# A change to a kernel

A Trainium2 kernel in raw Bass. Each change is traced through the code before it is run; then its result is given, and at the end why.

## The inputs

From the reference program:

~~~python
kernel_name = 'mk_gnn_resnorm_d4_gnn_r16_52c12a'
~~~

The reference program's inputs, by name, type and shape:

~~~text
x: float32 [6250, 32]
src: int32 [200000]
dst: int32 [200000]
edge_attr_16: float32 [200000, 16]
edge_attr_2: float32 [200000, 2]
edge_attr_32: float32 [200000, 32]
L0_gnn_eps: float32 [1]
L1_gnn_beta: float32 [1]
L2_gnn_weight: float32 [25, 32, 32]
L2_gnn_root_weight: float32 [32, 32]
L2_gnn_bias: float32 [32]
L3_gnn_edge_W: float32 [5, 16, 8]
L3_gnn_edge_b: float32 [5, 8]
L3_gnn_pre_W: float32 [5, 4, 24, 8]
L3_gnn_pre_b: float32 [5, 4, 8]
L3_gnn_post_W: float32 [5, 4, 32, 8]
L3_gnn_post_b: float32 [5, 4, 8]
L3_gnn_lin_W: float32 [5, 32, 32]
L3_gnn_lin_b: float32 [5, 32]
~~~

## The kernel

This version passes the check below. Parts that the changes do not touch are left out, as marked.

~~~python
from contextlib import ExitStack
import concourse.bass as bass
from concourse import mybir
F32 = mybir.dt.float32
I32 = mybir.dt.int32
BF16 = mybir.dt.bfloat16
F16 = mybir.dt.float16
ALU = mybir.AluOpType
ACT = mybir.ActivationFunctionType
AXX = mybir.AxisListType.X
NN = 6250
NC = 49
NP = 128 * NC
E = 200000
J = 1568
NE = 128 * J
C = 56
NCH = J // C
H = 14
NG = J // H
GR = 7
NGR = NC // GR
# ... lines 23 to 29 stand in the diff
C1 = 28
N1 = J // C1
class Chain:
    def __init__(self, sem):
        self.sem, self.n = sem, 0
    def up(self, instruction):
        self.n += 1
        return self.n
class Named:
    def __init__(self, make, tag, names, ended=()):
        self.sems, self.base = {}, {}
        free = list(ended)
        for n in names.split():
            self.sems[n], self.base[n] = free.pop(0) if free else (make(f"{tag}_{n}"), 0)
    def __getitem__(self, name):
        return self.sems[name]
    def at(self, name, value):
        return self.sems[name], self.base[name] + value
    def over(self, **ended):
        return [(self.sems[n], self.base[n] + v) for n, v in ended.items()]
def program(nc, x, src, dst, ea16, ea2, ea32, eps, beta, w2, root2, bias2,
            eW, eb, pW, pb, poW, pob, lW, lb, out):
    ctx = ExitStack()
    with ctx:
        ctx.enter_context(nc.allow_non_contiguous_dma(reason="small weights, flags and index rows"))
        def sem(name):
            return ctx.enter_context(nc.semaphore(name))
        def dram(name, shape, dt=F32):
            return nc.dram_tensor(name, shape, dt, kind="Internal").ap()
        def sb(st, name, shape, dt=F32):
            return st.enter_context(nc.sbuf_tensor(name, shape, dt))
# ... lines 61 to 65 left out
        AT = dram("AT", [16 * J, 128])
# ... lines 67 to 74 left out
        W1 = dram("W1", [NE + 16, 34])
        W2 = dram("W2", [NE + 16, 32])
        W3 = dram("W3", [NE + 16, 64])
# ... lines 78 to 84 stand in the diff
        iot = sb(ctx, "iot", [128, 128], BF16)
        ioti = sb(ctx, "ioti", [128, 128], I32)
        iotp = sb(ctx, "iotp", [128, 1])
# ... lines 88 to 104 left out
        cs = sb(ctx, "cnts", [128, NC])
# ... lines 106 to 113 left out
        ramp = sb(ctx, "ramp", [128, PG])
        bigs = sb(ctx, "bigs", [128, 2])
        class Ones:
            def __init__(self, st_, tag, full):
                self.AL = [sb(st_, tag + f"AL{i}", [128, H, 128], BF16) for i in range(2)]
                self.AH = [sb(st_, tag + f"AH{i}", [128, H, NC], BF16) for i in range(2)]
                self.ex = sb(st_, tag + "ex", [128, NC + 1])
# ... lines 121 to 129 stand in the diff
            o_pl = sb(ph, "opl", [128, 1], I32)
            o_kf = sb(ph, "okf", [128, J])
            o_pf = sb(ph, "opf", [128, 1])
            o_vi = sb(ph, "ovi", [128, J])
            o_vs = sb(ph, "ovs", [128, 2])
        with ExitStack() as ph:
            a_pos = sb(ph, "posd", [128, J], I32)
            with ExitStack() as ph2:
                a_Ki = sb(ph2, "aKi", [128, J], I32)
                a_lo = sb(ph2, "alo", [128, J])
                a_lob = sb(ph2, "alob", [128, J], BF16)
                a_hib = sb(ph2, "ahib", [128, J], BF16)
                AO_ = Ones(ph2, "a", True)
# ... lines 143 to 157 left out
        stb = sb(ctx, "stb", [128, 4, NC])
# ... lines 159 to 164 left out
        CO = sb(ctx, "co", [128, 5, 32])
        rc = sb(ctx, "rc", [128, NC])
        has = sb(ctx, "has", [128, NC])
# ... lines 168 to 174 stand in the diff
        lobd = sb(l0, "lobd", [128, J], BF16)
        hibd = sb(l0, "hibd", [128, J], BF16)
        BD = Ones(l0, "bd", False)
        G0 = [sb(l0, f"l0g{i}", [128, C, 32]) for i in range(2)]
        with ExitStack() as ph:
            k_ki = sb(ph, "ki", [128, J], I32)
            k_kf = sb(ph, "kf", [128, J])
            k_lo = sb(ph, "klo", [128, J])
            k_q = sb(ph, "kq", [128, J])
            k_pli = sb(ph, "pli", [128, 1], I32)
# ... lines 185 to 191 stand in the diff
                self.wn = sb(st_, tag + "wn", [64, 128])
                self.cn = sb(st_, tag + "cn", [64, 128])
                self.row = sb(st_, tag + "row", [128, 64])
                self.row2 = sb(st_, tag + "row2", [128, 64])
        with ExitStack() as ph:
# ... lines 197 to 200 left out
            F0 = Fix(ph, "f0")
        l0.close()
        with ExitStack() as ph:
# ... lines 204 to 210 left out
            M1 = sb(ph, "l1m", [128, J + 1])
            ev = sb(ph, "l1e", [128, C1])
# ... lines 213 to 247 left out
        with ExitStack() as ph:
# ... lines 249 to 262 left out
            on = sb(ph, "l2n", [128, C1, 2])
            O2 = [sb(ph, f"l2o{i}", [128, C1, 32]) for i in range(2)]
# ... lines 265 to 291 stand in the diff
        s_pads, s_zeroed = sem("pad_rows_stored"), sem("starts_zeroed")
        od = Named(sem, "order", "vec keys sum")
        met, met_sort = sem("all_met"), sem("all_met_in_sort")
        RANK = ("split oh used cnted base first p_oh at m1 hist cs csr lk red lb0 lb1 rows_t rows_c rows_w0 rows_w1")
        ra, rb, rd = Named(sem, "sorted", RANK), Named(sem, "bysrc", RANK), Named(sem, "bydst", "oh used cnted base first")
        def ranked(r):
            return r.over(split=1, oh=NG, used=NG, cnted=2, base=1, first=1, p_oh=NG, at=NG, m1=NG, hist=J + 1, cs=J,
                          csr=J, lk=NG, red=2 * NG, lb0=8 * NG, lb1=8 * NG, rows_t=13, rows_c=13, rows_w0=112,
                          rows_w1=96)
        sk = Named(sem, "sortkeys", "keys vec")
        so = Named(sem, "reorder", "pl0 pl1 packed ql0 ql1 unpacked qs0 qs1", ranked(ra))
        ss = Named(sem, "scattered", "sc0 sc1")
        sg = Named(sem, "seg", "vec keys pe pt out")
        sh = Named(sem, "segsrc", "vec keys pe pt out", sg.over(vec=2, keys=32, pe=1, pt=2, out=1))
        s_srcs, s_xin = sem("srcs_here"), sem("x_here")
        vec = sem("vector_chain")
        f_ = Named(sem, "fix", "row lastT carry carryT new back")
        ngs = [sem(f"node_rows_{g}") for g in range(NGR)]
        s_np = sem("node_places")
        ln = Named(sem, "norm", "var root")
        z0 = Named(sem, "l0", "g0 g1 e0 e1 added relu mask scan lay o0 o1")
        z1 = Named(sem, "l1", "sq root tab hat tabd hatd g0 g1 g2 k0 starts s0 s1 fill score ev em prod scan o0 o1 "
                              "cells celld sent0 sent1 row lastT fa fea fb feb carry carryT ma mea fixed")
        w3 = Named(sem, "w3", "zero loaded mm made", rd.over(oh=NG, used=NG, cnted=2, base=1))
# ... lines 316 to 322 stand in the diff
                   + z1.over(root=2, tab=2, hat=1, tabd=16, hatd=16, s0=16 * 28, s1=16 * 28, fill=N1, score=2 * N1,
                             ev=N1, em=N1, prod=N1, scan=N1, o0=16 * 28, o1=16 * 28, cells=16, celld=512,
# ... lines 325 to 345 left out
        def consts_v(e, vc):
# ... lines 347 to 354 left out
            vc.up(e.tensor_copy(iotP, ioti[:, :]).then_inc(vec, 1))
# ... lines 356 to 398 left out
            e.tensor_copy(o_kf[:, :], o_ki[:, :]).then_inc(od["vec"], 1)
            e.tensor_copy(o_pf[:, :], o_pl[:, :]).then_inc(od["vec"], 1)
            e.wait_ge(od["vec"], 3)
            e.tensor_tensor(o_vi[:, 1:J], o_kf[:, 1:J], o_kf[:, 0:J - 1], ALU.is_lt).then_inc(od["vec"], 1)
            e.tensor_tensor(o_vi[:, 0:1], o_kf[:, 0:1], o_pf[:, :], ALU.is_lt).then_inc(od["vec"], 1)
            e.wait_ge(od["vec"], 5)
            e.tensor_reduce(o_vs[:, 0:1], o_vi[:, :], AXX, ALU.add).then_inc(od["vec"], 1)
            e.memset(o_vs[:, 1:2], 1.0).then_inc(od["vec"], 1)
            e.wait_ge(od["sum"], 1)
            e.tensor_scalar(flag[:, :], ps[0][0:1, 0:1], 1.0, None, ALU.min).then_inc(od["vec"], 1)
# ... lines 409 to 411 left out
        def split_key_v(e, vc, Kf, rk, ti, lo, lob, hib, signal):
            a = vc.up(e.tensor_scalar(ti[:, :], Kf[:, :], 1.0 / 49, 0.5 / 49, ALU.mult, ALU.add).then_inc(vc.sem, 1))
            e.wait_ge(vc.sem, a)
            a = vc.up(e.tensor_copy(lo[:, :], ti[:, :]).then_inc(vc.sem, 1))
            e.wait_ge(vc.sem, a)
            a = vc.up(e.scalar_tensor_tensor(out=rk[:, :], in0=lo[:, :], scalar=-49.0, in1=Kf[:, :],
                                             op0=ALU.mult, op1=ALU.add).then_inc(vc.sem, 1))
            e.wait_ge(vc.sem, a)
            a = vc.up(e.tensor_scalar(Kf[:, :], rk[:, :], 0.0, None, ALU.is_lt).then_inc(vc.sem, 1))
            e.wait_ge(vc.sem, a)
            vc.up(e.tensor_tensor(lo[:, :], lo[:, :], Kf[:, :], ALU.subtract).then_inc(vc.sem, 1))
            a = vc.up(e.scalar_tensor_tensor(out=hib[:, :], in0=Kf[:, :], scalar=49.0, in1=rk[:, :],
                                             op0=ALU.mult, op1=ALU.add).then_inc(vc.sem, 1))
            e.wait_ge(vc.sem, a)
            e.tensor_copy(lob[:, :], lo[:, :]).then_inc(signal, 1)
        def rows_t(e, r, lo, ready=1):
            e.wait_ge(r["split"], ready)
            for i in range(13):
                w = min(128, J - 128 * i)
                if i >= 2:
                    e.wait_ge(r["rows_c"], i - 1)
                e.transpose(ps[i % 2][0:w, 0:128], lo[:, 128 * i:128 * i + w], ident[:, :]).then_inc(r["rows_t"], 1)
# ... lines 434 to 445 left out
        def one_hots_v(e, b, g, lob, hib, signal):
# ... lines 447 to 449 left out
            e.tensor_tensor(b.AL[s][:, :, :], iotP[:, None, :].to_broadcast([128, H, 128]),
                            lob[:, g * H:(g + 1) * H, None].to_broadcast([128, H, 128]),
                            ALU.is_equal).then_inc(signal, 1)
        def histogram_v(e, vc, r, b, lob, hib, cnt_t, first_t, bank, bank2):
# ... lines 454 to 459 left out
            e.wait_ge(r["used"], NG)
            e.tensor_copy(cnt_t[:, :], ps[bank][:, 0:NC]).then_inc(r["cnted"], 1)
# ... lines 462 to 471 left out
        def histogram_t(e, r, b, bank, bank2):
            for g in range(NG):
                s = g % 2
                e.wait_ge(r["oh"], g + 1)
                for j in range(H):
                    i = e.matmul(ps[bank][:, 0:NC], b.AL[s][:, j, :], b.AH[s][:, j, :],
                                 start=(g == 0 and j == 0), stop=(g == NG - 1 and j == H - 1))
                i.then_inc(r["used"], 1)
                if g < NG - 1:
                    yield
# ... lines 482 to 488 stand in the diff
                for k in range(2):
                    bk = lbanks[2 * s + k]
                    a = vc.up(e.tensor_tensor(b.pr[:, :, :], ps[bk][:, 0:7 * NC].rearrange("p (a b) -> p a b", a=7),
                                              b.AH[s][:, 7 * k:7 * k + 7, :], ALU.mult).then_inc(vc.sem, 1))
                    e.wait_ge(vc.sem, a)
                    with nc.allow_low_precision(reason="integers under 2**24"):
                        e.tensor_reduce(pos[:, g * H + 7 * k:g * H + 7 * k + 7], b.pr[:, :, :], AXX,
                                        ALU.add).then_inc(r["red"], 1)
                    e.wait_ge(r["red"], 2 * g + k + 1)
            for g in range(NG):
                s = g % 2
                one_hots_v(e, b, g, lob, hib, r["p_oh"])
# ... lines 501 to 511 stand in the diff
            sums(NG - 1)
        def places_t(e, r, b, first_t, bank, lbanks):
            e.wait_ge(r["first"], 1)
            e.matmul(ps[bank][:, 0:NC], ident[:, :], first_t[:, :], start=True, stop=False,
                     skip_group_check=True).then_inc(r["hist"], 1)
            for g in range(NG):
                s = g % 2
                e.wait_ge(r["p_oh"], g + 1)
                for j in range(H):
                    i = g * H + j
                    bk = lbanks[2 * s + j // 7]
                    o = NC * (j % 7)
                    e.wait_ge(r["cs"], i + 1)
                    e.matmul(ps[bank][:, 0:NC], b.AL[s][:, j, :], b.AH[s][:, j, :], start=False, stop=False,
                             skip_group_check=True).then_inc(r["hist"], 1)
                    if j == 0:
# ... lines 528 to 534 stand in the diff
                    m = e.matmul(ps[bk][:, o:o + NC], b.M1[s][:, j, :], b.AH[s][:, j, :], start=False, stop=True,
                                 skip_group_check=True)
                m.then_inc(r["lk"], 1)
                yield
        def places_s(e, r, b, bank):
            for g in range(NG):
# ... lines 541 to 549 stand in the diff
                s = g % 2
                if g == 0:
                    e.wait_ge(r["rows_w0"], 16 * 7)
                    e.wait_ge(r["rows_w1"], 16 * 6)
                if g >= 2:
                    e.wait_ge(r["m1"], g - 1)
                e.dma_start(b.LB[s][:, :, :], KT[g * H:(g + 1) * H, :].rearrange("(o j) p -> o j p", o=1)
                            .to_broadcast([128, H, 128])).then_inc(r[f"lb{s}"], 16)
                yield
        def run(steps):
            for _ in steps:
                pass
# ... lines 562 to 565 left out
        def sort_v(e):
            vc = Chain(sk["vec"])
            e.wait_ge(*sk.at("keys", 16))
            a = vc.up(e.tensor_copy(a_Kf[:, :], a_Ki[:, :]).then_inc(vc.sem, 1))
            e.wait_ge(vc.sem, a)
# ... lines 571 to 577 stand in the diff
                e.wait_ge(*so.at(f"pl{s}", 16 * 5 * (c // 2 + 1)))
                if c >= 2:
# ... lines 580 to 598 left out
        def sort_t(e):
# ... lines 600 to 602 left out
            e.wait_ge(ra["lk"], NG)
            meet_sort(e, 0)
            meet_sort(e, 1)
        def sort_s(e):
            rows_s(e, ra, a_ktb)
            run(places_s(e, ra, AO_, 2))
            e.wait_ge(ra["cs"], J)
# ... lines 610 to 714 left out
        def dst_segments_sp(e):
            e.dma_start(k_ki[:, :], dkeys).then_inc(sg["keys"], 16)
# ... lines 717 to 719 left out
        def dst_segments_v(e, vc):
            e.memset(k_pli[:, :], -1).then_inc(sg["vec"], 1)
            e.wait_ge(*sg.at("keys", 32))
            vc.up(e.tensor_copy(k_kf[:, :], k_ki[:, :]).then_inc(vec, 1))
            vc.up(e.tensor_copy(k_plf[:, :], k_pli[:, :]).then_inc(vec, 1))
            a = vc.up(e.tensor_copy(k0i[:, :], k_ki[:, 0:1]).then_inc(vec, 1))
            e.wait_ge(vec, a)
            segments_v(e, vc, sg, k_kf, k_plf, m01, mneg, pe, feq, contT, wT, k_q, segf)
            e.wait_ge(*sg.at("out", 1))
            split_key_v(e, vc, k_kf, k_q, k_ki, k_lo, lobd, hibd, sg["vec"])
            e.wait_ge(*sg.at("vec", 2))
# ... lines 731 to 737 stand in the diff
        def node_view(t):
            return t.rearrange("(p c) f -> p c f", p=128)
        def layernorm_v(e, vc, y, o, c0, c1, k, signal):
# ... lines 741 to 758 left out
            e.tensor_tensor(ov, yv, var[:, :, None].to_broadcast([128, n, 32]), ALU.mult).then_inc(signal, 1)
# ... lines 760 to 767 left out
        def fix_g_row(e, F, table, width, feq_t, k):
            e.indirect_dma_start(F.row[:, 0:width], None, table,
                                 bass.IndirectOffsetOnAxis(ap=feq_t[:, 0:1], axis=0)).then_inc(f_["row"], 16)
        def fix_g_back(e, F, table, width, feq_t, k):
            e.wait_ge(f_["new"], k + 1)
            e.indirect_dma_start(table, bass.IndirectOffsetOnAxis(ap=feq_t[:, 0:1], axis=0),
                                 F.row2[:, 0:width], None).then_inc(f_["back"], 16)
            e.wait_ge(f_["back"], 16 * (k + 1))
        def fix_t(e, F, lastcol, width, k):
            e.transpose(ps[6][0:width, 0:128], lastcol, ident[:, :]).then_inc(f_["lastT"], 1)
            e.wait_ge(f_["carry"], k + 1)
            e.transpose(ps[7][:, 0:width], F.cTr[0:width, :], ident[0:width, 0:width]).then_inc(f_["carryT"], 1)
        def fix_v(e, vc, F, width, kind, cT, wTt, k):
            b = vc.up(e.tensor_scalar(F.wn[:, :], wTt[:, :], -1.0, BIG, ALU.add, ALU.mult).then_inc(vec, 1))
            b = vc.up(e.tensor_scalar(F.cn[:, :], cT[:, :], -1.0, BIG, ALU.add, ALU.mult).then_inc(vec, 1))
            m = vc.up(e.memset(F.cTr[:, :], 0.0).then_inc(vec, 1))
            e.wait_ge(f_["lastT"], k + 1)
            a = vc.up(e.tensor_copy(F.eT[0:width, :], ps[6][0:width, 0:128]).then_inc(vec, 1))
            e.wait_ge(vec, a)
            for f0, f1, mx in kind:
                if mx:
                    m = vc.up(e.memset(F.cTr[f0:f1, 0:1], -BIG).then_inc(vec, 1))
# ... lines 790 to 794 left out
                c = vc.up(e.tensor_tensor(F.cTr[f0:f1, 1:128], F.sT[f0:f1, 0:127],
                                          (F.cn if mx else cT)[f0:f1, 1:128],
# ... lines 797 to 800 left out
            e.wait_ge(f_["row"], 16 * (k + 1))
            for f0, f1, mx in kind:
                c = vc.up(e.tensor_tensor(F.row2[:, f0:f1], F.row[:, f0:f1], ps[7][:, f0:f1],
                                          ALU.max if mx else ALU.add).then_inc(vec, 1))
            e.wait_ge(vec, c)
# ... lines 806 to 812 stand in the diff
        def rank_src_s(e):
            for _ in range(NG):
                yield
            yield from places_s(e, rb, B, 2)
        def rank_src_sp(e):
            for _ in range(NG):
                yield
            yield from places_sp(e, rb, B)
        def count_dst_v(e, vc):
            yield from histogram_v(e, vc, rd, BD, lobd, hibd, cnt, first, 3, 7)
# ... lines 823 to 839 left out
        def layer0_g(e):
# ... lines 841 to 843 left out
            e.wait_ge(z0["o0"], 16 * (NCH // 2))
# ... lines 845 to 871 left out
        def layer0_s(e, src_steps):
            def lay(c):
                e.wait_ge(z0["scan"], c + 1)
                if c >= 2:
                    e.wait_ge(z0[f"o{c % 2}"], 16 * (c // 2))
                e.copy(O0[c % 2][:, :, :], OF0[:, :, 1:C + 1].rearrange("p f j -> p j f")).then_inc(z0["lay"], 1)
# ... lines 878 to 891 left out
        def layer0_v(e, vc, src_steps, dst_steps):
            def scan(c):
                e.wait_ge(z0["mask"], c + 1)
                e.wait_ge(z0["relu"], c + 1)
                if c:
                    e.wait_ge(z0["lay"], c)
                    a_ = vc.up(e.tensor_copy(V0[:, :, 0], OF0[:, :, C]).then_inc(vec, 1))
                    e.wait_ge(vec, a_)
                e.tensor_tensor_scan(OF0.rearrange("p f j -> p (f j)"),
                                     MR0.rearrange("p f j -> p (f j)"),
                                     V0.rearrange("p f j -> p (f j)"), 0.0, ALU.mult,
                                     ALU.add).then_inc(z0["scan"], 1)
# ... lines 904 to 1249 left out
        def turn_t(e):
            for c in range(NCH):
                e.wait_ge(kg[f"e{c % 2}"], 16 * (c // 2 + 1))
                for k in range(7):
                    if c and k in (0, 4):
                        e.wait_ge(kg["c"], 2 * c - 1 + k // 4)
                    x_ = e.transpose(ps[k // 4][:, 128 * (k % 4):128 * (k % 4) + 128],
# ... lines 1257 to 1360 left out
        def edges2_v(e, vc):
# ... lines 1362 to 1370 left out
            for c in range(N1):
# ... lines 1372 to 1391 left out
                if c:
                    e.wait_ge(*z2.at("scan", c))
# ... lines 1394 to 1396 left out
                i.then_inc(z2["scan"], 1)
            e.wait_ge(*z2.at("scan", N1))
            fix_v(e, vc, F2, 32, [(0, 32, False)], cTs, wTs, 1)
            a = vc.up(e.tensor_scalar(stb[:, 0, :], cs[:, :], 1.0, None, ALU.max).then_inc(vec, 1))
            e.wait_ge(vec, a)
            a = vc.up(e.reciprocal(stb[:, 0, :], stb[:, 0, :]).then_inc(vec, 1))
# ... lines 1403 to 1416 left out
        def layer3_g(e):
            for l in range(5):
                e.wait_ge(*z3.at("tq", 16 * NGR * (l + 1)))
                for c in range(NCH):
# ... lines 1421 to 1427 stand in the diff
                e.wait_ge(*z3.at("o0", 16 * (l + 1) * NCH // 2))
                e.wait_ge(*z3.at("o1", 16 * (l + 1) * NCH // 2))
                fix_g_row(e, F3, W3, 64, feq, 2 + l)
                fix_g_back(e, F3, W3, 64, feq, 2 + l)
                node_gather_g(e, O3[0][:, 0:NC, :], W3, lastq)
        def layer3_sp(e):
            def products(l, g):
                e.wait_ge(*z3.at("qn", NGR * l + g + 1))
                e.dma_start(node_view(TQ)[:, GR * g:GR * g + GR, :], QN[:, GR * g:GR * g + GR, :]).then_inc(z3["tq"], 16)
            def keys(m):
                j = C * (m // NB3 % NCH) + C - KP + SB * (m % NB3)
                if m >= 2:
                    e.wait_ge(*z3.at("oh", m - 1))
                e.dma_start(KB[m % 2][:, :], KG[j:j + SB, :].rearrange("(o j) p -> o (j p)", o=1).to_broadcast(
                    [128, 128 * SB])).then_inc(z3[f"kb{m % 2}"], 16)
            def load(i):
                if i >= 2:
                    e.wait_ge(*z3.at("mm", 4 * (i - 1)))
                b = 7 * (i % NCH)
                e.dma_start(ET[i % 2][:, :, :], AT.rearrange("(b r) p -> r b p", r=128)[:, b:b + 7, :]).then_inc(
                    z3[f"e{i % 2}"], 16)
            def store(i):
                e.wait_ge(*z3.at("lay", 2 * i + 2))
                e.dma_start(slots(W3, i % NCH * C, C), O3[i % 2][:, :, :]).then_inc(z3[f"o{i % 2}"], 16)
# ... lines 1452 to 1456 left out
            for l in range(5):
                for c in range(NCH):
                    i = l * NCH + c
                    if i + 1 < ALL3:
                        load(i + 1)
# ... lines 1462 to 1469 stand in the diff
                        products(l + 1, g)
                    else:
# ... lines 1472 to 1482 left out
        def layer3_t(e):
            def products(l, g):
                c0, s, k = GR * g, g % 2, NGR * l + g
                e.wait_ge(*z3.at("xc", k + 1))
                if k:
                    e.wait_ge(*z3.at("qn", k))
# ... lines 1489 to 1495 left out
                for c in range(GR):
                    if c in (0, 4):
                        e.wait_ge(*z3.at("xts", 2 * k + (1 if c == 0 else 2)))
                    i = e.matmul(ps[5][:, 64 * c:64 * c + 64], XT[s][:, c, :], BPQ[:, l, :], start=True, stop=True)
                i.then_inc(z3["pq"], 1)
            def pick(r):
                m, c = r // SB, r % SB
# ... lines 1503 to 1509 stand in the diff
                x_.then_inc(z3["pk"], 1)
            def mix(l, i, d):
# ... lines 1512 to 1514 left out
                if m:
                    e.wait_ge(*z3.at("eev", m))
                for k in range(2 * d, min(2 * d + 2, 7)):
                    x_ = e.matmul(ps[3][:, 256 * (k % 2):256 * (k % 2) + 256], ET[i % 2][:, k, :],
                                  WR[:, l, :, :].rearrange("p a b -> p (a b)"), start=True, stop=True)
                x_.then_inc(z3["mm"], 1)
            for g in range(NGR):
                products(0, g)
            for l in range(5):
                e.wait_ge(*z3.at("xts", 2 * NGR * (l + 1)))
                e.wait_ge(*z3.at("qn", NGR * (l + 1)))
                for c in range(NCH):
                    i = l * NCH + c
                    if c == 0:
                        e.wait_ge(*z3.at("parts", l + 1))
                    for k in range(KP):
                        pick(KP * i + k)
                        if k in (10, 15, 17, 19):
                            mix(l, i, (10, 15, 17, 19).index(k))
                i = (l + 1) * NCH
# ... lines 1535 to 1542 stand in the diff
                    if q:
                        e.wait_ge(*z3.at("zts", 2 * q))
                    for c in range(GR):
                        k = c // 4
                        m = e.transpose(ps[k][:, (c % 4) * 128:(c % 4) * 128 + 128], Z[s][:, c, :], ident[:, :])
                        if c == 3:
                            m.then_inc(z3["zt"], 1)
                    m.then_inc(z3["zt"], 1)
                    if q:
                        e.wait_ge(*z3.at("masks", q))
                    for c in range(GR):
                        if c in (0, 4):
                            e.wait_ge(*z3.at("zts", 2 * q + (1 if c == 0 else 2)))
# ... lines 1556 to 1559 left out
        def layer3_s(e):
            def products(l, g):
# ... lines 1562 to 1565 left out
                e.copy(XT[s][:, 0:4, :], ps[3][0:32, 0:512].rearrange("p (a b) -> p a b", a=4)).then_inc(z3["xts"], 1)
                e.wait_ge(*z3.at("xt", 2 * k + 2))
                e.copy(XT[s][:, 4:7, :], ps[4][0:32, 0:384].rearrange("p (a b) -> p a b", a=3)).then_inc(z3["xts"], 1)
            def masks(i, step):
                row = m01[:, None, i % NCH * C:(i % NCH + 1) * C].to_broadcast([128, 32, C])
                if i:
                    e.wait_ge(*z3.at("scan", 4 * (i - 1) + 2 * step + 2))
                if step:
                    e.activation(MR[1][:, :, 1:C + 1], row, ACT.Identity, bias=bigs[:, 1:2],
                                 scale=BIG).then_inc(z3["mr"], 1)
                else:
                    e.copy(MR[0][:, :, 1:C + 1], row).then_inc(z3["mr"], 1)
            def lay(i, step):
                e.wait_ge(*z3.at("scan", 4 * i + 2 * step + 2))
                if i >= 2 and step == 0:
# ... lines 1581 to 1596 stand in the diff
            masks(0, 0)
            masks(0, 1)
# ... lines 1599 to 1618 stand in the diff
                    if l < 4:
                        masks(i + 1, step)
                for g in range(NGR):
                    s, q = g % 2, NGR * l + g
                    e.wait_ge(*z3.at("zt", 2 * q + 1))
                    if q >= 2:
                        e.wait_ge(*z3.at("nmm", q - 1))
                    e.copy(ZT[s][:, 0:4, :], ps[0][:, 0:512].rearrange("p (a b) -> p a b", a=4)).then_inc(z3["zts"], 1)
                    e.wait_ge(*z3.at("zt", 2 * q + 2))
                    e.copy(ZT[s][:, 4:7, :], ps[1][:, 0:384].rearrange("p (a b) -> p a b", a=3)).then_inc(z3["zts"], 1)
# ... lines 1629 to 1632 left out
        def layer3_v(e, vc):
            Zb = O3[0][:, 0:NC, :]
            def products(l, g):
# ... lines 1636 to 1639 left out
                if l:
                    e.wait_ge(*z3.at("tq", 16 * NGR * l))
                e.tensor_tensor(QN[:, c0:c0 + GR, :], pv[:, :, 32:64], C0[:, l, None, :].to_broadcast([128, GR, 32]),
# ... lines 1643 to 1649 stand in the diff
                a = vc.up(e.tensor_copy(QS[:, :, :, 0, :], by_group(QN)).then_inc(vec, 1))
                e.wait_ge(vec, a)
                a = vc.up(e.tensor_tensor(by_group(QR[0]), by_group(QN), QS[:, :, :, 0, :],
# ... lines 1653 to 1659 left out
                e.tensor_copy(QS[:, :, :, 2, :], by_group(QR[1])).then_inc(z3["parts"], 1)
            def one_hots(m, groups):
                if m == NB3 * ALL3:
                    return
                if groups[0] == 0:
                    e.wait_ge(*z3.at(f"kb{m % 2}", 16 * (m // 2 + 1)))
                    if m >= 2:
                        e.wait_ge(*z3.at("pk", SB * (m - 1)))
                for g in groups:
                    x_ = e.tensor_scalar(OH[m % 2][:, g, :], KB[m % 2][:, :], ramp[:, g:g + 1], None, ALU.is_equal)
                if groups[-1] == PG - 1:
# ... lines 1671 to 1714 stand in the diff
                                     psv[:, x0:x1], 0.0, op0, op1).then_inc(z3["scan"], 1)
# ... lines 1716 to 1728 stand in the diff
            for g in range(NGR):
                c0 = GR * g
                e.tensor_copy(XC[:, c0:c0 + GR, :], X[:, c0:c0 + GR, :]).then_inc(z3["xc"], 1)
            one_hots(0, range(PG))
# ... lines 1733 to 1735 left out
            for l in range(5):
                parts(l)
                for c in range(NCH):
                    i = l * NCH + c
                    for k in range(KP):
# ... lines 1741 to 1761 stand in the diff
                    scan(i, step, 1)
                e.wait_ge(*z3.at("scan", 4 * i + 4))
                fix_v(e, vc, F3, 64, [(0, 32, False), (32, 64, True)], contT, wT, 2 + l)
                for g in range(NGR):
                    c0, c1, s, q = GR * g, GR * g + GR, g % 2, NGR * l + g
                    w, zs = [128, GR, 32], Z[s]
                    if q >= 2:
                        e.wait_ge(*z3.at("zt", 2 * (q - 1)))
                    vc.up(e.tensor_copy(zs[:, :, 0:32], XC[:, c0:c1, :]).then_inc(vec, 1))
                    a = vc.up(e.tensor_tensor(nd[:, c0:c1, :], PN[:, c0:c1, :], cnt[:, c0:c1, None].to_broadcast(w),
# ... lines 1772 to 1784 left out
                    e.tensor_tensor(nd[:, c0:c1, :], ps[2][:, 0:32 * GR].rearrange("p (a b) -> p a b", b=32),
                                    CO[:, l, None, :].to_broadcast(w), ALU.add).then_inc(z3["masks"], 1)
                    e.wait_ge(*z3.at("masks", q + 1))
# ... lines 1788 to 1890 left out
        def tensor(e):
            order_t(e)
            with e.If(unordered(e)):
# ... lines 1894 to 1900 stand in the diff
            layer0_t(e, src_steps, dst_steps)
            e.wait_ge(f_["carryT"], 1)
# ... lines 1903 to 1908 left out
            rows_t(e, kg, q_kf, 2)
# ... lines 1910 to 1913 left out
            e.wait_ge(*z2.at("mm", 4 * NC))
# ... lines 1915 to 1962 left out
~~~

## The check

Each version is built for the chip and then run in the instruction-level simulator with its race detector on. The run must end, and the outputs must be finite and agree with the reference within bounds. A version can fail by a data race, a semaphore race, a deadlock, NaN or inf, wrong values, a read of memory that it has not written, or a refusal by the build. The simulator fills memory that was never written with NaN and refuses most reads of bytes that still belong to an earlier tile.

## Change 1, to the kernel above

~~~diff
--- before.py
+++ after.py
@@ -23,7 +23,7 @@
 PG = 10
 PH = 5
 KP = 20
-SB = 5
+SB = 10
 NB3 = KP // SB
 ALL3 = 5 * NCH
 BIG = 3.0e38
@@ -78,7 +78,7 @@
         ps = [ctx.enter_context(nc.psum_tensor(f"ps{i}", [128, 512], F32)) for i in range(4)]
         psv = ctx.enter_context(nc.psum_tensor("psv", [128, 2048], F32))
         ps += [psv[:, 512 * i:512 * i + 512] for i in range(4)]
-        iotP, triP = ps[6][:, 256:384], ps[6][:, 384:512]
+        iotP, triP, loP = ps[6][:, 256:384], ps[6][:, 384:512], ps[6][:, 0:18 * H]
         ident = sb(ctx, "ident", [128, 128])
         slt = sb(ctx, "slt", [128, 128])
         trib = sb(ctx, "trib", [128, 128], BF16)
@@ -121,9 +121,10 @@
                 self.rs = sb(st_, tag + "rs", [128, 2])
                 if full:
                     self.AT = [sb(st_, tag + f"AT{i}", [128, H, 128]) for i in range(2)]
+                    self.EQ = sb(st_, tag + "EQ", [128, H, 128], BF16)
                     self.M1 = [sb(st_, tag + f"M1{i}", [128, H, 128], BF16) for i in range(2)]
                     self.LB = [sb(st_, tag + f"LB{i}", [128, H, 128], BF16) for i in range(2)]
-                    self.Cs = [sb(st_, tag + f"Cs{i}", [128, NC]) for i in range(2)]
+                    self.Cs = sb(st_, tag + "Cs", [128, 8, NC])
                     self.pr = sb(st_, tag + "pr", [128, 7, NC])
         with ExitStack() as ph:
             o_ki = sb(ph, "oki", [128, J], I32)
@@ -168,7 +169,6 @@
         early, bgs, l0 = ExitStack(), ExitStack(), ExitStack()
         p4 = sb(early, "p4", [128, J, 4], I32)
         poss = sb(early, "poss", [128, J], I32)
-        lofs = sb(bgs, "lofs", [128, J])
         lobs = sb(bgs, "lobs", [128, J], BF16)
         hibs = sb(bgs, "hibs", [128, J], BF16)
         B = Ones(bgs, "b", True)
@@ -185,7 +185,11 @@
             k_plf = sb(ph, "plf", [128, 1])
             k_ktb = [sb(ph, f"ksktb{i}", [128, 128], BF16) for i in range(2)]
         class Fix:
-            def __init__(self, st_, tag):
+            def __init__(self, st_, tag, room=None):
+                if room is not None:
+                    self.eT, self.sT, self.cTr, self.wn, self.cn = (room[0:64, 128 * i:128 * i + 128] for i in range(5))
+                    self.row, self.row2 = room[:, 640:704], room[:, 704:768]
+                    return
                 self.eT = sb(st_, tag + "eT", [64, 128])
                 self.sT = sb(st_, tag + "sT", [64, 128])
                 self.cTr = sb(st_, tag + "cT", [64, 128])
@@ -265,27 +269,27 @@
             F2 = Fix(ph, "f2")
         with ExitStack() as ph:
             XC = sb(ph, "xc", [128, NC, 32])
-            QN = sb(ph, "qn", [128, PG * PH, 32])
             PN = RX
             G3 = [sb(ph, f"l3g{i}", [128, C, 32]) for i in range(2)]
             ET = [sb(ph, f"l3t{i}", [128, 7, 128]) for i in range(2)]
             V3 = psv[:, 0:32 * (C + 1)].rearrange("p (f j) -> p f j", j=C + 1)
             OF = [sb(ph, f"l3of{i}", [128, 32, C + 1]) for i in range(2)]
-            MR = [sb(ph, f"l3mr{i}", [128, 32, C + 1]) for i in range(2)]
+            MR = [sb(ph, f"l3mr{i}", [128, 32, C + 1], BF16) for i in range(2)]
             O3 = [sb(ph, f"l3o{i}", [128, C, 64]) for i in range(2)]
             Z, ZT = ([t_[:, :, :].rearrange("p a b -> p (a b)")[:, 896 * i:896 * i + 896].rearrange(
                 "p (a b) -> p a b", b=128) for i in range(2)] for t_ in G3)
-            XT = [OF[i][0:32, :, :].rearrange("p a b -> p (a b)")[:, 0:896].rearrange("p (a b) -> p a b", b=128)
-                  for i in range(2)]
+            XT = [OF[0][0:32, :, :].rearrange("p a b -> p (a b)")[:, 896 * i:896 * i + 896].rearrange(
+                "p (a b) -> p a b", b=128) for i in range(2)]
+            QN = OF[1][:, :, :].rearrange("p a b -> p (a b)")[:, 0:PG * PH * 32].rearrange("p (a b) -> p a b", b=32)
             QR = [O3[1][:, 0:50, :].rearrange("p a b -> p (a b)")[:, 1600 * i:1600 * i + 1600].rearrange(
                 "p (a b) -> p a b", b=32) for i in range(2)]
             QS = sb(ph, "qs", [128, PG, 32, 3, PH], BF16)
             KB = [sb(ph, f"kb{i}", [128, SB * 128], F16) for i in range(2)]
             OH = [sb(ph, f"oh{i}", [128, PG, SB * 128], BF16) for i in range(2)]
-            M5 = [sb(ph, f"m5{i}", [128, KP, PH]) for i in range(2)]
-            PA = [sb(ph, f"pa{i}", [128, 32 * 3, PH]) for i in range(2)]
-            PT = [sb(ph, f"pt{i}", [128, 32 * 3, PH]) for i in range(2)]
-            F3 = Fix(ph, "f3")
+            M5 = [stb[:, :, :].rearrange("p a b -> p (a b)")[:, 50 * i:50 * i + 50].bitcast(BF16).rearrange(
+                "p (a b) -> p a b", b=PH) for i in range(2)]
+            PT = [sb(ph, f"pt{i}", [128, 32 * 3, PH]) for i in range(3)]
+            F3 = Fix(ph, "f3", OF[0][:, :, :].rearrange("p a b -> p (a b)"))
         s_const = sem("const_made")
         s_dst, s_src, s_x = sem("dst_loaded"), sem("src_loaded"), sem("x_loaded")
         s_a32, s_a16, s_a2 = sem("a32_loaded"), sem("a16_loaded"), sem("a2_loaded")
@@ -316,7 +320,7 @@
         z2 = Named(sem, "l2", "g0 g1 g2 w xt xtv mm evs evv y0 y1 rmm rx t4 prod scan o0 o1",
                    z1.over(g0=16 * C1 * 19, g1=16 * C1 * 19, g2=16 * C1 * 18) + ranked(rb))
         kg = Named(sem, "pickkeys", "split rows_t rows_c rows_w0 rows_w1 e0 e1 t c w0 w1")
-        z3 = Named(sem, "l3", "g0 g1 e0 e1 oh ev eva red m5 add scan lay o0 o1 kb0 kb1 tq out qn parts pk mm eev mr z zt zts "
+        z3 = Named(sem, "l3", "g0 g1 e0 e1 oh ev red m5 add scan lay o0 o1 kb0 kb1 tq out qn parts pk mm eev mr z zt zts "
                               "nmm masks xc xt xts pq",
                    z0.over(g0=16 * C * 14, g1=16 * C * 14, e0=16 * 14, e1=16 * 14, added=NCH, relu=NCH, mask=NCH, scan=NCH,
                            lay=NCH, o0=16 * 14, o1=16 * 14)
@@ -482,7 +486,7 @@
             e.wait_ge(r["cnted"], 2)
             e.matmul(ps[bank2][:, 0:1], slt[:, :], b.ex[:, NC:NC + 1], start=True, stop=True).then_inc(r["base"], 1)
             yield
-        def places_v(e, vc, r, b, lof, lob, hib, pos, lbanks):
+        def places_v(e, vc, r, b, lob, hib, pos, lbanks):
             def sums(g):
                 s = g % 2
                 e.wait_ge(r["lk"], g + 1)
@@ -501,11 +505,18 @@
                 e.wait_ge(r[f"lb{s}"], 16 * (g // 2 + 1))
                 e.tensor_scalar(b.AT[s][:, :, :], b.LB[s][:, :, :], iotp[:, 0:1], None,
                                 ALU.is_equal).then_inc(r["at"], 1)
-                for j in range(H):
-                    x_ = e.scalar_tensor_tensor(out=b.M1[s][:, j, :], in0=b.LB[s][:, j, :],
-                                                scalar=lof[:, g * H + j:g * H + j + 1], in1=triP,
-                                                op0=ALU.is_equal, op1=ALU.mult)
-                x_.then_inc(r["m1"], 1)
+                if g:
+                    e.wait_ge(r["m1"], g)
+                if g % 18 == 0:
+                    w = min(18, NG - g) * H
+                    a = vc.up(e.tensor_copy(loP[:, 0:w], lob[:, g * H:g * H + w]).then_inc(vc.sem, 1))
+                    e.wait_ge(vc.sem, a)
+                a = vc.up(e.tensor_tensor(b.EQ[:, :, :], b.LB[s][:, :, :],
+                                          loP[:, g % 18 * H:(g % 18 + 1) * H, None].to_broadcast([128, H, 128]),
+                                          ALU.is_equal).then_inc(vc.sem, 1))
+                e.wait_ge(vc.sem, a)
+                e.tensor_tensor(b.M1[s][:, :, :], b.EQ[:, :, :], triP[:, None, :].to_broadcast([128, H, 128]),
+                                ALU.mult).then_inc(r["m1"], 1)
                 if g:
                     sums(g - 1)
                 yield
@@ -528,7 +539,7 @@
                         e.wait_ge(r["at"], g + 1)
                     if g >= 2:
                         e.wait_ge(r["red"], 2 * (g - 2) + j // 7 + 1)
-                    e.matmul(ps[bk][:, o:o + NC], b.AT[s][:, j, :], b.Cs[i % 2][:, :], start=True, stop=False,
+                    e.matmul(ps[bk][:, o:o + NC], b.AT[s][:, j, :], b.Cs[:, i % 8, :], start=True, stop=False,
                              skip_group_check=True).then_inc(r["csr"], 1)
                     if j == 0:
                         e.wait_ge(r["m1"], g + 1)
@@ -541,9 +552,9 @@
                 for j in range(H):
                     i = g * H + j
                     e.wait_ge(r["hist"], i + 1)
-                    if i >= 2:
-                        e.wait_ge(r["csr"], i - 1)
-                    e.copy(b.Cs[i % 2][:, :], ps[bank][:, 0:NC]).then_inc(r["cs"], 1)
+                    if i >= 8 and i % 4 == 0:
+                        e.wait_ge(r["csr"], i - 4)
+                    e.copy(b.Cs[:, i % 8, :], ps[bank][:, 0:NC]).then_inc(r["cs"], 1)
                 yield
         def places_sp(e, r, b):
             for g in range(NG):
@@ -571,7 +582,7 @@
             split_key_v(e, vc, a_Kf, a_rk, a_Ki, a_lo, a_lob, a_hib, ra["split"])
             e.wait_ge(ra["split"], 1)
             run(histogram_v(e, vc, ra, AO_, a_lob, a_hib, cnt, first, 2, 7))
-            run(places_v(e, vc, ra, AO_, a_lo, a_lob, a_hib, a_pos, (4, 5, 0, 1)))
+            run(places_v(e, vc, ra, AO_, a_lob, a_hib, a_pos, (4, 5, 0, 1)))
             meet_sort(e, 0)
             for c in range(NCH):
                 s = c % 2
@@ -731,7 +742,7 @@
             e.wait_ge(s_srcs, 16)
             a = vc.up(e.tensor_copy(k_kf[:, :], srcs[:, :]).then_inc(vec, 1))
             e.wait_ge(vec, a)
-            split_key_v(e, vc, k_kf, k_q, k_ki, lofs, lobs, hibs, rb["split"])
+            split_key_v(e, vc, k_kf, k_q, k_ki, k_lo, lobs, hibs, rb["split"])
             e.wait_ge(rb["split"], 1)
         def slots(t, j0, n):
             return t[0:NE, :].rearrange("(p j) f -> p j f", p=128)[:, j0:j0 + n, :]
@@ -806,7 +817,7 @@
             e.sem_inc(f_["new"], 1)
         def rank_src_v(e, vc):
             yield from histogram_v(e, vc, rb, B, lobs, hibs, cs, firsts, 2, 7)
-            yield from places_v(e, vc, rb, B, lofs, lobs, hibs, poss, (4, 5, 0, 1))
+            yield from places_v(e, vc, rb, B, lobs, hibs, poss, (4, 5, 0, 1))
         def rank_src_t(e):
             yield from histogram_t(e, rb, B, 2, 7)
             yield from places_t(e, rb, B, firsts, 2, (4, 5, 0, 1))
@@ -1421,7 +1432,7 @@
                     i = l * NCH + c
                     s = i % 2
                     if i >= 2:
-                        e.wait_ge(*z3.at("add", 4 * (i - 1)))
+                        e.wait_ge(*z3.at("add", 2 * (i - 1)))
                     for j in range(C - KP):
                         e.indirect_dma_start(G3[s][:, j, :], None, TQ, bass.IndirectOffsetOnAxis(
                             ap=srcs[:, c * C + j:c * C + j + 1], axis=0)).then_inc(z3[f"g{s}"], 16)
@@ -1462,8 +1473,8 @@
                     for b in range(NB3):
                         if NB3 * i + b + 2 < NB3 * ALL3:
                             keys(NB3 * i + b + 2)
-                        if c and b == 2:
-                            store(i - 1)
+                    if c:
+                        store(i - 1)
                 store(l * NCH + NCH - 1)
                 for g in range(NGR):
                     if l < 4:
@@ -1503,7 +1514,7 @@
                 if c == 0:
                     e.wait_ge(*z3.at("oh", m + 1))
                 if r >= 3:
-                    e.wait_ge(*(z3.at("eva", (r - 3) // 4 + 1) if r % 4 == 2 else z3.at("ev", r - 2 - (r - 2) // 4)))
+                    e.wait_ge(*z3.at("red", r - 2))
                 for g in range(PG):
                     x_ = e.matmul(ps[r % 3][:, 0:480], OH[m % 2][:, g, 128 * c:128 * c + 128],
                                   QS[:, g, :, :, :].rearrange("p f s h -> p (f s h)"), start=g == 0, stop=g == PG - 1)
@@ -1535,8 +1546,7 @@
                 e.wait_ge(*z3.at("lay", 2 * i))
                 e.wait_ge(*z3.at("eev", 4 * i))
                 fix_t(e, F3, O3[(i - 1) % 2][:, C - 1, :], 64, 2 + l)
-                e.wait_ge(*z3.at("ev", KP * i * 3 // 4))
-                e.wait_ge(*z3.at("eva", KP * i // 4))
+                e.wait_ge(*z3.at("red", KP * i))
                 for g in range(NGR):
                     s, q = g % 2, NGR * l + g
                     e.wait_ge(*z3.at("z", q + 1))
@@ -1581,16 +1591,6 @@
                     e.wait_ge(*z3.at(f"o{i % 2}", 16 * (i // 2)))
                 e.copy(O3[i % 2][:, :, 32 * step:32 * step + 32],
                        OF[step][:, :, 1:C + 1].rearrange("p f j -> p j f")).then_inc(z3["lay"], 1)
-            def by_h(r):
-                c, n = r % KP, r // 4
-                e.wait_ge(*z3.at("pk", r + 1))
-                if n >= 2:
-                    e.wait_ge(*z3.at("red", r - 7))
-                e.wait_ge(*z3.at("m5", r // KP + 1))
-                for h in range(PH):
-                    x_ = e.activation(PA[n % 2][:, :, h], ps[r % 3][:, 0:480].rearrange("p (a h) -> p a h", h=PH)[:, :, h],
-                                      ACT.Copy, scale=M5[r // KP % 2][:, c, h:h + 1])
-                x_.then_inc(z3["eva"], 1)
             for g in range(NGR):
                 products(0, g)
             e.wait_ge(*z3.at("mr", 1))
@@ -1599,20 +1599,17 @@
             for l in range(5):
                 for c in range(NCH):
                     i = l * NCH + c
-                    for k in range(KP):
-                        if k % 4 == 3:
-                            by_h(KP * i + k)
-                        if c and k in (8, 13):
-                            lay(i - 1, k // 13)
-                            masks(i, k // 13)
-                        if k >= 15 and k % 2 or k == 14:
-                            d = 0 if k == 14 else (k - 13) // 2
-                            e.wait_ge(*z3.at("mm", 4 * i + d + 1))
-                            if i:
-                                e.wait_ge(*z3.at("scan", 4 * i))
-                            w = 16 if d < 3 else 8
-                            e.copy(V3[:, :, 16 * d + 1:16 * d + w + 1].rearrange("p f j -> p j f"),
-                                   ps[3][:, 0:32 * w].rearrange("p (a b) -> p a b", b=32)).then_inc(z3["eev"], 1)
+                    if c:
+                        for step in range(2):
+                            lay(i - 1, step)
+                            masks(i, step)
+                    for d in range(4):
+                        e.wait_ge(*z3.at("mm", 4 * i + d + 1))
+                        if i and d == 0:
+                            e.wait_ge(*z3.at("scan", 4 * i))
+                        w = 16 if d < 3 else 8
+                        e.copy(V3[:, :, 16 * d + 1:16 * d + w + 1].rearrange("p f j -> p j f"),
+                               ps[3][:, 0:32 * w].rearrange("p (a b) -> p a b", b=32)).then_inc(z3["eev"], 1)
                 i = (l + 1) * NCH - 1
                 for step in range(2):
                     lay(i, step)
@@ -1643,7 +1640,9 @@
                                 ALU.add).then_inc(z3["qn"], 1)
             def parts(l):
                 def by_group(t_):
-                    return t_[:, :, :].rearrange("p (g h) f -> p g f h", g=PG)
+                    return t_.rearrange("p (g h) f -> p g f h", g=PG)
+                z_ = vc.up(e.memset(QN[:, NC:PG * PH, :], 0.0).then_inc(vec, 1))
+                e.wait_ge(vec, z_)
                 e.wait_ge(*z3.at("qn", NGR * (l + 1)))
                 if l:
                     e.wait_ge(*z3.at("pk", KP * l * NCH))
@@ -1671,44 +1670,38 @@
                     x_.then_inc(z3["oh"], 1)
             def by_h(r):
                 e.wait_ge(*z3.at("pk", r + 1))
-                n = r - r // 4
-                if n >= 2:
-                    e.wait_ge(*z3.at("red", r - 1 - (r % 4 < 2)))
-                e.tensor_tensor(PT[n % 2][:, :, :], ps[r % 3][:, 0:480].rearrange("p (a h) -> p a h", h=PH),
+                e.tensor_tensor(PT[r % 3][:, :, :], ps[r % 3][:, 0:480].rearrange("p (a h) -> p a h", h=PH),
                                 M5[r // KP % 2][:, r % KP, None, :].to_broadcast([128, 96, PH]),
                                 ALU.mult).then_inc(z3["ev"], 1)
             def together(r):
-                if r % 4 == 3:
-                    e.wait_ge(*z3.at("eva", r // 4 + 1))
-                    p = PA[r // 4 % 2]
-                else:
-                    e.wait_ge(*z3.at("ev", r + 1 - r // 4))
-                    p = PT[(r - r // 4) % 2]
-                e.tensor_reduce(G3[r // KP % 2][:, C - KP + r % KP, :], p[:, :, :].rearrange(
+                e.wait_ge(*z3.at("ev", r + 1))
+                e.tensor_reduce(G3[r // KP % 2][:, C - KP + r % KP, :], PT[r % 3][:, :, :].rearrange(
                     "p (f s) h -> p f (s h)", s=3), AXX, ALU.add).then_inc(z3["red"], 1)
             def add(i, d):
-                w = 16 if d < 3 else 8
                 if d == 0:
                     e.wait_ge(*z3.at("red", KP * (i + 1)))
                     e.wait_ge(*z3.at(f"g{i % 2}", 16 * (C - KP) * (i // 2 + 1)))
-                e.wait_ge(*z3.at("eev", 4 * i + 4))
-                v = V3[:, :, 16 * d + 1:16 * d + w + 1]
-                e.tensor_tensor(v, v, G3[i % 2][:, 16 * d:16 * d + w, :].rearrange("p j f -> p f j"),
+                    e.wait_ge(*z3.at("eev", 4 * i + 4))
+                v = V3[:, :, 28 * d + 1:28 * d + 29]
+                e.tensor_tensor(v, v, G3[i % 2][:, 28 * d:28 * d + 28, :].rearrange("p j f -> p f j"),
                                 ALU.add).then_inc(z3["add"], 1)
-            def scan(i, step, half):
-                op0, op1 = ((ALU.mult, ALU.add), (ALU.add, ALU.max))[step]
-                f0, k = 16 * half, 4 * i + 2 * step + half
-                if k:
-                    e.wait_ge(*z3.at("scan", k))
+            def lead(i, step):
+                if i:
+                    e.wait_ge(*z3.at("scan", 4 * i + 2 * step))
                 if i % NCH:
-                    a = vc.up(e.tensor_copy(V3[:, f0:f0 + 16, 0], OF[step][:, f0:f0 + 16, C]).then_inc(vec, 1))
+                    a_ = vc.up(e.tensor_copy(V3[:, :, 0], OF[step][:, :, C]).then_inc(vec, 1))
                 else:
-                    a = vc.up(e.memset(V3[:, f0:f0 + 16, 0], -BIG if step else 0.0).then_inc(vec, 1))
-                e.wait_ge(vec, a)
-                e.wait_ge(*z3.at("add", 4 * i + 4))
+                    a_ = vc.up(e.memset(V3[:, :, 0], -BIG if step else 0.0).then_inc(vec, 1))
+                e.wait_ge(vec, a_)
+                e.wait_ge(*z3.at("add", 2 * i + 2))
                 e.wait_ge(*z3.at("mr", 2 * i + step + 2))
                 if i:
                     e.wait_ge(*z3.at("lay", 2 * i + step - 1))
+            def scan(i, step, half):
+                op0, op1 = ((ALU.mult, ALU.add), (ALU.add, ALU.max))[step]
+                f0 = 16 * half
+                if half == 0:
+                    lead(i, step)
                 x0, x1 = (C + 1) * f0, (C + 1) * (f0 + 16)
                 e.tensor_tensor_scan(OF[step][:, :, :].rearrange("p f j -> p (f j)")[:, x0:x1],
                                      MR[step][:, :, :].rearrange("p f j -> p (f j)")[:, x0:x1],
@@ -1716,13 +1709,11 @@
             def which(i):
                 j0 = i % NCH * C + C - KP
                 if i >= 2:
-                    e.wait_ge(*z3.at("eva", KP // 4 * (i - 1)))
-                    e.wait_ge(*z3.at("ev", KP * 3 // 4 * (i - 1)))
+                    e.wait_ge(*z3.at("ev", KP * (i - 1)))
                 e.tensor_tensor(M5[i % 2][:, :, :], hpb[:, j0:j0 + KP, None].to_broadcast([128, KP, PH]),
                                 iot[:, None, 0:PH].to_broadcast([128, KP, PH]), ALU.is_equal).then_inc(z3["m5"], 1)
             a = vc.up(e.memset(MR[0][:, :, 0], 0.0).then_inc(vec, 1))
             b = vc.up(e.memset(MR[1][:, :, 0], -BIG).then_inc(vec, 1))
-            vc.up(e.memset(QN[:, NC:PG * PH, :], 0.0).then_inc(vec, 1))
             vc.up(e.memset(bigs[:, 1:2], -BIG).then_inc(vec, 1))
             e.wait_ge(vec, vc.n)
             e.sem_inc(z3["mr"], 1)
@@ -1741,21 +1732,19 @@
                         r = KP * i + k
                         if k == 0:
                             e.wait_ge(*z3.at("m5", i + 1))
-                        if k % 4 != 3:
-                            by_h(r)
+                        by_h(r)
                         if k:
                             together(r - 1)
-                        if k % SB < 4:
-                            one_hots(r // SB + 1, ((0, 1, 2), (3, 4, 5), (6, 7), (8, 9))[k % SB])
-                        if c and 2 <= k < 6:
-                            add(i - 1, k - 2)
-                        if c and k in (7, 8, 11, 12):
-                            scan(i - 1, k // 11, int(k in (8, 12)))
+                        one_hots(r // SB + 1, (k % SB,))
+                        if c and k in (2, 4):
+                            add(i - 1, k // 4)
+                        if c and k in (6, 8, 11, 13):
+                            scan(i - 1, k // 11, int(k in (8, 13)))
                         if k == 16 and i + 1 < ALL3:
                             which(i + 1)
                     together(KP * i + KP - 1)
                 i = (l + 1) * NCH - 1
-                for d in range(4):
+                for d in range(2):
                     add(i, d)
                 for step in range(2):
                     scan(i, step, 0)
@@ -1894,7 +1883,7 @@
                 sort_t(e)
                 sort_end(e)
             segments_t(e, sg, pe)
-            rows_t(e, rb, lofs)
+            rows_t(e, rb, k_lo)
             e.wait_ge(rb["rows_t"], 13)
             meet(e, 1)
             src_steps, dst_steps = rank_src_t(e), count_dst_t(e)
~~~

### Trace

1. Hunks in order.
 - `SB` 5→10, so `NB3` = 2; `KB`, `OH` and the `oh`/`kb` counts change.
 - `loP` is added in bank 6, columns 0:252.
 - `Ones` gains `EQ`; `Cs` becomes one tile of 8 slots. `lofs` goes.
 - `Fix` may live in a passed `room`.
 - Layer 3: `MR` is BF16; `XT` lies in `OF[0]`, `QN` in `OF[1]`, `M5` in `stb`, `F3` in `OF[0]`; `PA` goes, `PT` has 3 slots.
 - Names: `eva` goes.
 - `places_v/t/s`: new mask pair, `Cs` indexing, new `csr` wait.
 - Source split and `rows_t` use `k_lo`.
 - Layer 3 bodies: `add` in 2 pieces, scalar `by_h` removed, `lead` split out of `scan`, one-hot groups one per step, `QN` memset moved into `parts`.

2. Does `loP` clash in bank 6? It covers 0:252 and `iotP` starts at 256. At g = 0, 18, ..., 108 the copy fills w = 252 (at 108, 4·14 = 56) and is waited on. The previous reader, the `EQ` compare, was also waited on through `vc.sem`, so reload is ordered. Each tensor_tensor has one PSUM input, as the Trainium skill's PSUM page demands. `EQ` is rewritten only after `e.wait_ge(r["m1"], g)`. The values 0..127 are exact in bf16. Within the printed places code, tensor uses banks 2, 4, 5, 0, 1, so bank 6 is not written there.

3. Can `Cs` be overwritten early? Copy i uses slot i%8 and needs csr ≥ i−7. At i = 8 the wait is csr ≥ 4, which serves copies 8..11 (11 needs 4). At i = 12, csr ≥ 8 serves up to 15. At the last trip, i = 1564, csr ≥ 1560 serves 1567. Tensor reaches csr i−4 with cs only up to i−4, so there is no cycle. Closed by arithmetic.

4. Is `k_lo` sound as the source low part? The dst split ends with sg vec 2, which vector awaits before the src split rewrites `k_lo`. `rows_t` waits `rb["split"]`, signalled after the subtract that makes `lo` final, since the preceding wait counts both increments. Tensor waits `rows_t` ≥ 13 before `meet(e, 1)`, so later reuse of that space lies behind the meet, whose body is left out.

5. Do the shifted semaphores of `z3` hold? Each name takes semaphore and base together through `at`, so dropping `eva` moves both. `scan` takes z0's `lay`, `lay` takes z0's `o1` at 224, `o0` takes z1's `root` at 2. Bases come from finished phases. No printed line contradicts a total.

6. Layer 3 pipeline, chunk i = 0, then 1, then 27. `pick(r)` waits `red` ≥ r−2, that is together(r−3), so bank r%3 is free and `PT[r%3]` is free by the time `by_h(r)` sees pk r+1. Vector makes together(r−3) at step r−2, so tensor is not starved. One-hot m = 2i+1 is built over k = 0..9, m = 2i+2 over k = 10..19; its keys were issued by SP during chunk i−1 or earlier, before the store that needs `lay`. `mix(i,1)` after pick 15 needs eev 4i+1, which needs scan 4i, made at k = 13 of chunk i. No cycle appears.

7. `add` for d = 0,1 covers columns 1..56; `layer3_g` waits add 2(i−1), matching. `lead` waits the previous pair of scan halves before rewriting `V3[:, :, 0]`. M5 takes 50 floats = 100 bf16 = 20·5, within `stb`'s 196; whether `stb` has other users in layer 3 cannot be seen where lines are left out.

8. `QN` in `OF[1]`: 1600 ≤ 1824 floats. Scan (0, 1) overwrites it after `add` saw the gathers, which follow `tq`, so the store from `QN` has ended. The next layer's products write `QN` after fix_v's `lastT` wait, and `fix_t` issues `lastT` only after `lay` ≥ 2i. The padding memset in `parts` now runs every layer, which the aliasing requires. This one is ordered.

9. `F3` in `OF[0]`: is the last chunk's `OF[0]` fully read when the fix begins? Readers: scalar `lay(27, 0)` copies `OF[0][:, :, 1:C + 1]`, gated by scan ≥ 4·27+2 = 110, and increments lay to 55. Writers: after the last scans vector does `e.wait_ge(*z3.at("scan", 4 * i + 4))`, its own 112, then `fix_v(e, vc, F3, ...)`. The first three instructions there write `F.wn`, `F.cn`, and memset `F.cTr`, all before `e.wait_ge(f_["lastT"], k + 1)`. These are now `OF[0]` partitions 0:64, columns 384:512, 512:640 and 256:384, all inside the range that `lay(27, 0)` reads.

10. Could an earlier vector wait imply lay 55? `lead(27, 1)` waits lay ≥ 2·27+1−1 = 54, i.e. `lay(26, 1)`. Its `mr` wait is 57, which is `masks(27, 1)`, issued by scalar before `lay(27, 0)`. `add` waits eev 112, also issued earlier on scalar. The `red` and `g` waits come from vector and gpsimd. The waits between scan 110 and the `wn` write therefore include nothing that follows `lay(27, 0)`. Scalar and vector are separate queues, and the Trainium skill's overview says engines meet only through semaphores. With a separate `F3` the early `wn` write was harmless; inside `OF[0]` it is an unordered write against a read, at layer 0 already.

11. Remaining uses of the room: `F.row` is filled by a DMA after `o0`/`o1`, whose stores follow lay 2i+2, so it is ordered. `XT` holds 2·896 = 1792 ≤ 1824; the next layer's products come behind the fix and node work, as far as printed.

12. Space: `OH` grows 25600 bytes, `KB` 2560 and `PT` 1920, against savings in `QN`, `MR`, `M5`, `PA`, `F3`; the total cannot be formed from printed lines. bf16 of −3e38 is finite, and the max in the scan absorbs a sum that overflows to −inf.

13. Weighing: a build refusal over space stays possible without support. The ordering fault in steps 9 and 10 exists on every schedule, since no chain of semaphores links `lay(27, 0)` to fix_v's writes of `wn`, `cn` and `cTr`. The forecast is that the race detector reports `OF[0]` between scalar's copy and vector's first fix instructions, at the end of the first layer-3 pass.

Verdict before the run: it fails with a data race (chance of passing: 9 in 100).

### Result

The version failed with a data race.

~~~text
RaceCondition: Single-core race (core 0)
WRITE(l3of0) without proper synchronization with prior op READ(l3of0) which is Activation instruction #2460, but this WRITE is only synchronized with Activation instructions through #2459.
Prior Instruction I-11974 : ACT TensorCopy wait:S[l1_tab]>=210 out=[dt.float32@l3o1_set:[[3584, 128], [64, 56], [1, 32]]] in=[dt.float32@l3of0_set+1:[[1824, 128], [1, 56], [57, 32]]]  update:S[l0_o1]++1
Current Instruction I-33079 : DVE TensorScalarPtr wait:S[l0_o0]>=336 out=[dt.float32@l3of0_set+384:[[1824, 64], [1, 128]]] in=[dt.float32@wT_set:[[128, 64], [1, 128]], -1, 300000000000000000000000000000000000000] op0=AluOpType.add reverse0=False op1=AluOpType.mult reverse1=False apply_transpose=False is_tensor_scalar_addr=False is_scalar_tensor_tensor=False is_tensor_tensor_scan=False negate_second_output=False  update:S[vector_chain]++1
~~~

## Trying a fix

Steps 9 and 10 found this: I-11974 is `lay(27, 0)` reading `l3of0`, and I-33079, waiting 336 = 224 + 112, is `fix_v` writing `F.wn` at column 384. Vector must await lay 2i+1 before `fix_v`; waiting there also covers `F.cn` and `F.cTr`.

~~~diff
--- before.py
+++ after.py
@@ -1751,4 +1751,5 @@
                     scan(i, step, 1)
                 e.wait_ge(*z3.at("scan", 4 * i + 4))
+                e.wait_ge(*z3.at("lay", 2 * i + 1))
                 fix_v(e, vc, F3, 64, [(0, 32, False), (32, 64, True)], contT, wT, 2 + l)
                 for g in range(NGR):
~~~

At the end of each pass, lay 2i+1 counts the last scalar copy out of `OF[0]`, so all three early writes follow it. That copy needs only scans already issued and an older store, so no cycle arises. The remaining risk is a hidden second fault, chiefly `M5` in `stb`, where `which(i + 1)` precedes node work that is partly left out. A pass is more likely than not. Chance of passing: 82 in 100.

The patched version passed the check.

The run confirms that waiting for `lay` ≥ 2i+1 before `fix_v` closes the reported race and that no second fault shows in the simulator; the patched version was not run on a chip. The patch cures the fault with the exact count needed. It gives up only the overlap of `fix_v`'s first three writes with `lay(i, 0)`. The forecast's doubt over `M5` in `stb` guessed at left-out node work, and the check reported nothing there.

## Why change 1 failed

The deciding rule is that engines are ordered only by semaphores; it stands in the Trainium skill's overview. Before the change `F3` had its own tensors, so `fix_v` could write `wn`, `cn` and `cTr` ahead of its `lastT` wait without touching anything that scalar reads. A chip has the same unordered write against a read; whether it loses the timing there is not run.

The trace in hindsight. Steps 9 and 10 decided it. Step 5 is false in "`scan` takes z0's `lay`": the message shows `scan` on `l0_o0`, so `scan` takes z0's `o0`. Its other two pairs stand: the message shows `lay` on `l0_o1`, and `o1` on `l1_tab` fits `o0` on `root`, the name before. Step 6's "chunk i−1 or earlier" holds only for the keys of m = 2i+1: `keys(NB3 * i + b + 2)` issues those of m = 2i+2 in SP's chunk i, still before `store(i - 1)`. Step 7's wait in `lead` stands under `if i:`, so it does not hold for `lead(0, 1)`: there vector writes `V3[:, :, 0]` behind its own scans with no wait on `scan`, but they are covered by the wait for `ev` ≥ 30 in `together(29)`, since vector's `by_h(29)` raises that count after both scans, and the check reported nothing. Step 12's open doubt over space is settled: the version built. Step 4 rested on the left-out body of `meet`, and step 7 left open whether unseen lines use `stb`; the patched version leaves both as they were and passed.

To carry over. When a scratch tile is moved into a buffer that another engine also uses, check its first write, even one issued before the routine's own waits, against that engine's last read or write of the same bytes.
